# A change to a kernel

A Trainium2 kernel in Tile for eight cores. Each change is traced through the code before it is run; then its result is given, and at the end why.

## The kernel

This version passes the check below.

~~~python
import numpy as np
import ml_dtypes
import concourse.bass as bass
import concourse.tile as tile
from concourse import mybir
F32 = mybir.dt.float32
F32R = mybir.dt.float32r
F16 = mybir.dt.float16
BF = mybir.dt.bfloat16
ACTF = mybir.ActivationFunctionType
ALU = mybir.AluOpType
AX = mybir.AxisListType
NB = 4
D = 256
S = 256
EPS = 1e-5
def input_shard_spec():
    mesh = ("core_a", "core_b", "hbm")
    return {"x": (mesh, None, None), "cond_1024": (mesh, None)}
def _tables():
    inv = 1.0 / (10000.0 ** (np.arange(0, 16, 2, dtype=np.float32) / 16.0))
    t = np.arange(S, dtype=np.float32)
    f = np.outer(inv.astype(np.float32), t).astype(np.float32)
    cos, sin = np.cos(f), np.sin(f)
    cos16 = np.concatenate([cos, cos], 0)
    sin16 = np.concatenate([sin, -sin], 0)
    rope = np.stack([np.tile(cos16, (8, 1)), np.tile(sin16, (8, 1))], 1)
    p = np.arange(128)
    odd = (p % 32) // 16
    mask = np.zeros((128, 4), np.float32)
    mask[:, 0] = odd == 0
    mask[:, 1] = odd == 1
    mask[:, 2] = (p % 32 == 16) | (p % 32 == 17)
    mask[:, 3] = (p % 32 == 0) | (p % 32 == 1)
    ident = np.eye(128, dtype=np.float32)
    swap = ident[(p // 16) * 16 + (p % 16 + 8) % 16]
    mats = np.stack([ident] + [m * (odd == e)[None, :] for e in range(2) for m in (ident, swap)], 1)
    return rope.astype(np.float32), mask, mats
def kernel(tc: tile.TileContext, ins: dict, outs: list) -> None:
    nc = tc.nc
    rope_np, mask_np, mats_np = _tables()
    rope_d = nc.inline_tensor(np.ascontiguousarray(rope_np), name="rope_tab")
    mask_d = nc.inline_tensor(np.ascontiguousarray(mask_np), name="mask_tab")
    mats_d = nc.inline_tensor(np.ascontiguousarray(mats_np).astype(ml_dtypes.bfloat16), name="mats_tab")
    import contextlib
    with contextlib.ExitStack() as es:
        cp = es.enter_context(tc.sbuf_pool(name="const", bufs=1))
        wk_ = es.enter_context(tc.sbuf_pool(name="work", bufs=2))
        w12 = es.enter_context(tc.sbuf_pool(name="work12", bufs=12))
        w3 = es.enter_context(tc.sbuf_pool(name="work3", bufs=3))
        w4 = es.enter_context(tc.sbuf_pool(name="work4", bufs=4))
        w1b = es.enter_context(tc.sbuf_pool(name="work1", bufs=1))
        pg = es.enter_context(tc.psum_pool(name="pg", bufs=3))
        po = es.enter_context(tc.psum_pool(name="po", bufs=1))
        ps1 = es.enter_context(tc.psum_pool(name="ps1", bufs=2))
        ps2 = es.enter_context(tc.psum_pool(name="ps2", bufs=2))
        def const(shape, dt, name):
            return cp.tile(shape, dt, name=name)
        def g(shape, dt, name):
            return pg.tile(shape, dt, name=name, tag="g")
        V, A, P, T = nc.vector, nc.scalar, nc.gpsimd, nc.tensor
        warm = const([128, 512], BF, "warm")
        V.memset(warm[:], 0.0)
        def wtile(name, kc, n):
            return const([128, kc, n], BF, name)
        def wload(t, name, eng):
            eng.dma_start(out=t[:], in_=ins[name][:, :].rearrange("(c p) o -> p c o", p=128))
        xs = const([128, 2 * NB, D], BF, "xs")
        mats = const([128, 5, 128], BF, "mats")
        ident = mats[:, 0, :]
        mask = const([128, 4], F32, "mask")
        rope = const([128, 2, S], F32, "rope")
        w1 = [wtile(f"w1_{n}", 2, 256) for n in range(2)]
        w2 = [wtile(f"w2_{n}", 2, 512) for n in range(2)]
        wq, wk, wv, wo = (wtile(n, 2, 256) for n in ("wq", "wk", "wv", "wo"))
        wg, wu = (wtile(n, 2, 1024) for n in ("wg", "wu"))
        wd = wtile("wd", 8, 256)
        wgn, wbn, wpn = (wtile(n, 2, 256) for n in ("wgn", "wbn", "wpn"))
        wqkv = const([128, 2, 3, D], BF, "wqkv")
        bqkv = const([128, 2, 3], BF, "bqkv")
        R0 = const([10, D], BF, "R0")
        R1 = const([11, D], BF, "R1")
        def xload(eng, b):
            eng.dma_start(out=xs[:, 2 * b:2 * b + 2, :], in_=ins["x"][b].rearrange("(q p) d -> p q d", p=128))
        def rload(eng, R, k, name, n=1):
            eng.dma_start(out=R[k:k + n, :], in_=ins[name][:].rearrange("(k d) -> k d", k=n))
        nc.sync.dma_start(out=R0[0:4, :], in_=ins["cond_1024"][:, :])
        rload(nc.scalar, R0, 4, "L0_cond_t1_b1")
        nc.gpsimd.dma_start(out=mats[:], in_=mats_d[:, :, :])
        wload(w1[0], "L0_cond_t1_w1", nc.sync)
        xload(nc.scalar, 0)
        rload(nc.gpsimd, R0, 5, "L0_cond_t1_b2", 2)
        rload(nc.scalar, R0, 7, "L0_cond_w_norm1")
        rload(nc.gpsimd, R0, 8, "L0_cond_bq")
        rload(nc.gpsimd, R0, 9, "L0_cond_bk")
        wload(wq, "L0_cond_wq", nc.sync)
        wload(w2[0], "L0_cond_t1_w2", nc.sync)
        wload(wk, "L0_cond_wk", nc.scalar)
        nc.gpsimd.dma_start(out=mask[:], in_=mask_d[:, :])
        nc.scalar.dma_start(out=rope[:], in_=rope_d[:, :, :])
        wload(wv, "L0_cond_wv", nc.sync)
        for b in range(1, NB):
            xload(nc.sync, b)
        R1ROWS = {}
        k = 0
        for nm, n in (("L0_cond_t2_b1", 1), ("L0_cond_t2_b2", 2), ("L0_cond_w_norm2", 1), ("L0_cond_bv", 1), ("L0_cond_bo", 1),
                      ("L1_cond_ln_g", 1), ("L1_cond_ln_b", 1), ("L1_cond_bg", 1), ("L1_cond_bb", 1), ("L1_cond_bp", 1)):
            R1ROWS[nm[8:]] = k
            rload(nc.gpsimd, R1, k, nm, n)
            k += n
        wload(wo, "L0_cond_wo", nc.sync)
        wload(w1[1], "L0_cond_t2_w1", nc.sync)
        wload(w2[1], "L0_cond_t2_w2", nc.sync)
        wload(wg, "L0_cond_w_gate", nc.sync)
        wload(wu, "L0_cond_w_up", nc.sync)
        wload(wd, "L0_cond_w_down", nc.sync)
        nc.sync.dma_start(out=wqkv[:], in_=ins["L1_cond_Wqkv"][:, :].rearrange("(c p j) i -> p c j i", p=128, j=3))
        wload(wgn, "L1_cond_Wg", nc.sync)
        wload(wbn, "L1_cond_Wb", nc.sync)
        wload(wpn, "L1_cond_Wp", nc.sync)
        nc.gpsimd.dma_start(out=bqkv[:], in_=ins["L1_cond_bqkv"][:].rearrange("(c p j) -> p c j", p=128, j=3))
        nhalf = const([128, 2], F32, "nhalf")
        V.memset(nhalf[:], -0.5)
        def rstd(out, var):
            V.tensor_scalar(out=out, in0=var, scalar1=EPS, scalar2=None, op0=ALU.add)
            P.tensor_tensor(out=out, in0=out, in1=nhalf[:, 0:1], op=ALU.pow)
        ones = const([1, 128], BF, "ones")
        V.memset(ones[:], 1.0)
        msts = []
        for i in range(2):
            m = const([128, 2, 4, 64], BF, f"mst{i}")
            P.memset(m[:], 0.0)
            msts.append(m)
        vxs = []
        for i in range(NB):
            vx = const([128, 2, 16, 18], F16, f"vx{i}")
            P.memset(vx[:], 1.0)
            vxs.append(vx)
        ident16 = const([128, 128], F16, "ident16")
        matr = const([128, 5, 128], F32R, "matr")
        identr = matr[:, 0, :]
        RT0 = const([128, 2, 10], BF, "RT0")
        RT1 = const([128, 2, 11], BF, "RT1")
        def cols(R, RT, n):
            pr = g([128, 2, 12], BF, "pr")
            for c in range(2):
                T.transpose(pr[:, c, 0:n], R[:, 128 * c:128 * c + 128], ident[0:n, 0:n])
            V.tensor_copy(out=RT[:], in_=pr[:, :, 0:n])
        cols(R0, RT0, 10)
        cT = RT0[:, :, 0:4]
        b1 = [RT0[:, :, 4], None]
        b2 = [RT0[:, :, 5:7], None]
        wn = [RT0[:, :, 7], None]
        bq, bk = RT0[:, :, 8], RT0[:, :, 9]
        def r1c(nm):
            return RT1[:, :, R1ROWS[nm]]
        def to_r(src, nm, eng, perm=False):
            t = const([128, 2, 256], F32R, nm)
            if not perm:
                if eng is A:
                    A.copy(out=t[:], in_=src[:])
                else:
                    eng.tensor_copy(out=t[:], in_=src[:])
            else:
                o = t[:].rearrange("p c (h t e) -> p (c h) t e", t=2, e=8)
                s_ = src[:].rearrange("p c (h t e) -> p (c h) t e", t=2, e=8)
                for k in range(2):
                    eng.tensor_copy(out=o[:, :, k, :], in_=s_[:, :, 1 - k, :])
            return t
        r1 = const([128, 8], F32, "r1")
        sq = const([128, 8], F32, "sq")
        dhi = const([128, 8, 128], BF, "dhi")
        dlo = const([128, 8, 128], BF, "dlo")
        def stat0(b):
            stat0a(b)
            stat0b(b)
        def stat0a(b):
            t0 = 2 * b
            for t in (t0, t0 + 1):
                junk = wk_.tile([128, D], F32, name="junk")
                A.activation(junk[:], xs[:, t, :], ACTF.Square, accum_out=sq[:, t:t + 1])
            V.tensor_scalar(out=r1[:, t0:t0 + 2], in0=sq[:, t0:t0 + 2], scalar1=1.0 / D, scalar2=EPS, op0=ALU.mult, op1=ALU.add)
            P.tensor_tensor(out=r1[:, t0:t0 + 2], in0=r1[:, t0:t0 + 2], in1=nhalf[:, 0:2], op=ALU.pow)
        def stat0b(b):
            for t in (2 * b, 2 * b + 1):
                V.tensor_scalar(out=dhi[:, t, :], in0=ident, scalar1=r1[:, t:t + 1], scalar2=None, op0=ALU.mult)
                V.scalar_tensor_tensor(out=dlo[:, t, :], in0=ident, scalar=r1[:, t:t + 1], in1=dhi[:, t, :], op0=ALU.mult, op1=ALU.subtract)
        stat0(0)
        V.tensor_copy(out=matr[:], in_=mats[:])
        wq_r = to_r(wq, "wq_r", A)
        wk_r = to_r(wk, "wk_r", A)
        wv_r = to_r(wv, "wv_r", A)
        bcol = const([128, 2, 2], F32, "bcol")
        for i, bb_ in enumerate((bq, bk)):
            V.tensor_copy(out=bcol[:, i, :], in_=bb_)
        ada = []
        def cond0(n):
            z = g([128, 2, NB], F32, f"z{n}")
            for oc in range(2):
                for kc in range(2):
                    T.matmul(z[:, oc, :], w1[n][:, kc, 128 * oc:128 * oc + 128], cT[:, kc, :], start=kc == 0, stop=kc == 1)
            z2 = const([128, 2, NB], F32, f"z2{n}")
            V.tensor_tensor(out=z2[:], in0=z[:], in1=b1[n].unsqueeze(2).to_broadcast([128, 2, NB]), op=ALU.add)
            th = const([128, 2, NB], F32, f"th{n}")
            A.activation(th[:], z2[:], ACTF.Tanh, scale=0.5)
            yield
            h2 = const([128, 2, NB], F32, f"h2{n}")
            V.scalar_tensor_tensor(out=h2[:], in0=th[:], scalar=1.0, in1=z2[:], op0=ALU.add, op1=ALU.mult)
            hh = const([128, 2, 2, NB], BF, f"hh{n}")
            h3 = const([128, 2, NB], F32, f"h3{n}")
            V.tensor_copy(out=hh[:, :, 0, :], in_=h2[:])
            V.tensor_tensor(out=h3[:], in0=h2[:], in1=hh[:, :, 0, :], op=ALU.subtract)
            V.tensor_copy(out=hh[:, :, 1, :], in_=h3[:])
            yield
            ss = g([128, 4, NB], F32, f"ss{n}")
            for oc in range(4):
                for j, (kc, hl) in enumerate([(0, 0), (0, 1), (1, 0), (1, 1)]):
                    T.matmul(ss[:, oc, :], w2[n][:, kc, 128 * oc:128 * oc + 128], hh[:, kc, hl, :], start=j == 0, stop=j == 3)
            sb = const([128, 4, NB], F32, f"sb{n}")
            for k in range(2):
                V.scalar_tensor_tensor(out=sb[:, 2 * k:2 * k + 2, :], in0=ss[:, 2 * k:2 * k + 2, :], scalar=0.5, in1=b2[n][:, :, k].unsqueeze(2).to_broadcast([128, 2, NB]), op0=ALU.mult, op1=ALU.add)
            a = const([128, 2, NB], F32, f"a{n}")
            V.scalar_tensor_tensor(out=a[:], in0=sb[:, 0:2, :], scalar=1.0, in1=wn[n].unsqueeze(2).to_broadcast([128, 2, NB]), op0=ALU.add, op1=ALU.mult)
            ada.append((a, sb))
            yield
        for _ in cond0(0):
            pass
        def fold_row(bias_cols, w, brow, nm):
            pr = g([1, D], F32, nm + "p")
            T.matmul(pr[:], bias_cols[:, 0:1], w[:, 0, :], start=True, stop=False)
            T.matmul(pr[:], bias_cols[:, 1:2], w[:, 1, :], start=False, stop=False)
            T.matmul(pr[:], ident[0:11, brow:brow + 1], R1[:], start=False, stop=True)
            row = const([1, D], F16, nm)
            V.tensor_copy(out=row[:], in_=pr[:])
            return row
        rows_ = {}
        def prep_l0():
            cols(R1, RT1, 11)
            b1[1] = r1c("t2_b1")
            k = R1ROWS["t2_b2"]
            b2[1] = RT1[:, :, k:k + 2]
            wn[1] = r1c("w_norm2")
            P.tensor_copy(out=ident16[:], in_=ident)
            yield
            yield from cond0(1)
            rows_[0] = fold_row(r1c("bv"), wo, R1ROWS["bo"], "row0")
            yield
        L1 = {}
        def prep_l1():
            def tr(src_fn, nm, eng, scale=None):
                dst = const([128, 2, 256], BF, nm)
                pt = g([128, 2, 256], BF, nm + "p")
                for kc in range(2):
                    for oc in range(2):
                        T.transpose(pt[:, kc, 128 * oc:128 * oc + 128], src_fn(oc)[:, 128 * kc:128 * kc + 128], ident)
                if scale is not None:
                    V.tensor_scalar(out=dst[:], in0=pt[:], scalar1=scale, scalar2=None, op0=ALU.mult)
                elif eng is A:
                    A.copy(out=dst[:], in_=pt[:])
                else:
                    V.tensor_copy(out=dst[:], in_=pt[:])
                return dst
            for j, nm in enumerate(("wqT", "wkT", "wvT")):
                L1[nm] = tr(lambda oc, j=j: wqkv[:, oc, j, :], nm, A)
                yield
            L1["wpT"] = tr(lambda oc: wpn[:, oc, :], "wpT", V, 1.0 / 16.0)
            yield
            wgT = tr(lambda oc: wgn[:, oc, :], "wgT", A)
            yield
            wbT = tr(lambda oc: wbn[:, oc, :], "wbT", A)
            yield
            gp = g([128, 2, 2, NB], F32, "gp")
            for i, w in enumerate((wgT, wbT)):
                for oc in range(2):
                    for kc in range(2):
                        T.matmul(gp[:, i, oc, :], w[:, kc, 128 * oc:128 * oc + 128], cT[:, kc, :], start=kc == 0, stop=kc == 1)
            def bc(nm):
                return r1c(nm).unsqueeze(2).to_broadcast([128, 2, NB])
            gb = const([128, 2, 2, NB], F32, "gb")
            V.tensor_tensor(out=gb[:, 0], in0=gp[:, 0], in1=bc("bg"), op=ALU.add)
            V.tensor_tensor(out=gb[:, 1], in0=gp[:, 1], in1=bc("bb"), op=ALU.add)
            Ac = const([128, 2, NB], F32, "Ac")
            Bc = const([128, 2, NB], F32, "Bc")
            V.tensor_tensor(out=Ac[:], in0=gb[:, 0], in1=bc("ln_g"), op=ALU.mult)
            V.tensor_tensor(out=Bc[:], in0=gb[:, 0], in1=bc("ln_b"), op=ALU.mult)
            V.tensor_tensor(out=Bc[:], in0=Bc[:], in1=gb[:, 1], op=ALU.add)
            L1["A"], L1["B"] = Ac, Bc
            yield
            def sel(nm):
                k = R1ROWS[nm]
                return ident[0:11, k:k + 1].to_broadcast([11, 128])
            lnp = g([128, 2, D], F32, "lnp")
            for i, nm in enumerate(("ln_g", "ln_b")):
                T.matmul(lnp[:, i, :], sel(nm), R1[:], start=True, stop=True)
            lnb = const([128, 2, D], F32, "lnb")
            A.copy(out=lnb[:], in_=lnp[:])
            At = const([128, NB, D], F32, "At")
            Bt = const([128, NB, D], F32, "Bt")
            L1["At"], L1["Bt"] = At, Bt
            for b in range(NB):
                pb = g([128, 2, D], F32, "pb")
                for i, (w, nm) in enumerate(((wgT, "bg"), (wbT, "bb"))):
                    for kc in range(2):
                        T.matmul(pb[:, i, :], cT[:, kc, b:b + 1].to_broadcast([128, 128]), w[:, kc, :], start=kc == 0, stop=False)
                    T.matmul(pb[:, i, :], sel(nm), R1[:], start=False, stop=True)
                gbt = wk_.tile([128, 2, D], F32, name="gbt")
                A.copy(out=gbt[:], in_=pb[:])
                P.tensor_tensor(out=At[:, b, :], in0=gbt[:, 0, :], in1=lnb[:, 0, :], op=ALU.mult)
                P.tensor_tensor(out=Bt[:, b, :], in0=gbt[:, 0, :], in1=lnb[:, 1, :], op=ALU.mult)
                P.tensor_tensor(out=Bt[:, b, :], in0=gbt[:, 1, :], in1=Bt[:, b, :], op=ALU.add)
                yield
            L1["row"] = fold_row(bqkv[:, :, 2], L1["wpT"], R1ROWS["bp"], "row1")
            qb = const([128, 2, 2], F32, "qb")
            for i in range(2):
                V.tensor_copy(out=qb[:, i, :], in_=bqkv[:, :, i])
            L1["qb"] = qb
            yield
        WARM = 0
        st8 = {}
        def s1_pair(l, b, c, qt, rp):
            u = st8[l, b]
            if ("negm", c) not in u:
                u["negm", c] = wk_.tile([128, 2, 4, 2], F32, name="negm")
            mms, fins = [], []
            for r in (2 * rp, 2 * rp + 1):
                s1 = ps1.tile([128, 2, S], F32, name="s1")
                for _ in range(WARM):
                    T.matmul(s1[:].rearrange("p a b -> p (a b)"), warm[:, 0:128], warm[:], start=True, stop=True)
                mms.append([lambda r=r, f=f, s1=s1: T.matmul(s1[:, f, :], u["qm"][32 * r:32 * r + 32, c, 1 - f, 128 * qt:128 * qt + 128],
                                                            u["ka"][32 * r:32 * r + 32, c, 1 - f, :], start=True, stop=True) for f in range(2)])
                fins.append(lambda r=r, s1=s1: V.tensor_reduce(out=u["negm", c][:, qt, r, :], in_=s1[:], axis=AX.X, op=ALU.max, negate=True))
            return mms, fins
        def mx_split(l, b, c):
            u = st8[l, b]
            mst, negm = msts[c], u["negm", c]
            V.tensor_copy(out=mst[:, :, :, 0:34:33], in_=negm[:])
            V.tensor_tensor(out=mst[:, :, :, 2:36:33], in0=negm[:], in1=mst[:, :, :, 0:34:33], op=ALU.subtract)
        def mx_qa(l, b, c):
            u = st8[l, b]
            mst = msts[c]
            mT = g([128, 2, S], F32, "mT")
            idq = identr if l == 0 else ident
            for e in range(2):
                T.matmul(mT[:, e, :], idq, u["qm"][:, c, e, :], start=True, stop=False)
                for qt in range(2):
                    T.matmul(mT[:, e, 128 * qt:128 * qt + 128], mst[:, qt, :, :].rearrange("p r (k f) -> p f (r k)", f=2)[:, 1 - e, :],
                             ident, start=False, stop=qt == 1)
            qa = wk_.tile([128, 2, S], F32R if l == 0 else BF, name=f"qa{l}")
            A.copy(out=qa[:], in_=mT[:])
            u["qa", c] = qa
        def s2_pair(l, b, c, kc, rp):
            u = st8[l, b]
            qa = u["qa", c]
            mms, fins = [], []
            for r in (2 * rp, 2 * rp + 1):
                s2 = ps2.tile([128, 2, S], F32, name="s2")
                mms.append([lambda r=r, e=e, s2=s2: T.matmul(s2[:, e, :], u["ka"][32 * r:32 * r + 32, c, e, 128 * kc:128 * kc + 128],
                                                            qa[32 * r:32 * r + 32, e, :], start=True, stop=True) for e in range(2)])
                def fin(r=r, s2=s2):
                    pt = w12.tile([128, 2, S], F16, name="pt")
                    A.activation(pt[:], s2[:], ACTF.Exp, scale=0.25 if l == 0 else 1.0)
                    u["pt", r, kc] = pt
                fins.append(fin)
            return mms, fins
        def pv_pair(l, b, c, rp):
            u = st8[l, b]
            if rp == 0:
                u["O"] = po.tile([128, 2, 8, 18], F32, name="O")
            O = u["O"]
            for r in (2 * rp, 2 * rp + 1):
                for e in range(2):
                    h = 2 * r + e
                    for qt in range(2):
                        for kc in range(2):
                            T.matmul(O[:, qt, h, 0:17], u["pt", r, kc][:, e, 128 * qt:128 * qt + 128],
                                     u["vx"][:, kc, 8 * c + h, 0:17], start=kc == 0, stop=kc == 1)
            if rp == 1:
                if c == 0:
                    u["at"] = wk_.tile([128, 2, D], F16, name="at")
                rz = wk_.tile([128, 2, 8], F32, name="rz")
                V.reciprocal(out=rz[:], in_=O[:, :, :, 16])
                V.tensor_tensor(out=u["at"][:, :, 128 * c:128 * c + 128].rearrange("p q (h d) -> p q h d", d=16),
                                in0=O[:, :, :, 0:16], in1=rz[:].unsqueeze(3).to_broadcast([128, 2, 8, 16]), op=ALU.mult)
        def attn_T(l, b):
            at = st8[l, b]["at"]
            aT = wk_.tile([128, 2, S], F16, name="aT")
            pT = g([128, 2, S], F16, "pT")
            for fc in range(2):
                for qt in range(2):
                    T.transpose(pT[:, fc, 128 * qt:128 * qt + 128], at[:, qt, 128 * fc:128 * fc + 128], ident16[:])
            A.copy(out=aT[:], in_=pT[:])
            st8[l, b]["aT"] = aT
        x1 = const([128, 8, D], F32, "x1")
        def out_proj(aT, w, row):
            wp = g([128, 2, D], F32, "wp")
            for qt in range(2):
                for kc in range(2):
                    T.matmul(wp[:, qt, :], aT[:, kc, 128 * qt:128 * qt + 128], w[:, kc, :], start=kc == 0, stop=False)
                T.matmul(wp[:, qt, :], ones[:], row[:], start=False, stop=True)
            return wp
        def l0_pre(b):
            a, sb = ada[0]
            px = g([128, 2, S], F32, "px")
            for fc in range(2):
                for qt in range(2):
                    t = 2 * b + qt
                    T.matmul(px[:, fc, 128 * qt:128 * qt + 128], xs[:, t, 128 * fc:128 * fc + 128], dhi[:, t, :], start=True, stop=False)
                    T.matmul(px[:, fc, 128 * qt:128 * qt + 128], xs[:, t, 128 * fc:128 * fc + 128], dlo[:, t, :], start=False, stop=True)
            nx = wk_.tile([128, 2, S], F32R, name="nx")
            for fc in range(2):
                A.activation(nx[:, fc, :], px[:, fc, :], ACTF.Identity, scale=a[:, fc, b:b + 1], bias=sb[:, 2 + fc, b:b + 1])
            yield
            tts = []
            for i, w in enumerate((wq_r, wk_r)):
                pq = g([128, 2, S], F32, "pq")
                for oc in range(2):
                    for kc in range(2):
                        T.matmul(pq[:, oc, :], w[:, kc, 128 * oc:128 * oc + 128], nx[:, kc, :], start=kc == 0, stop=kc == 1)
                tt = wk_.tile([128, 2, 2, S], F32R, name="tt")
                for j in range(2):
                    for oc in range(2):
                        V.scalar_tensor_tensor(out=tt[:, j, oc, :], in0=pq[:, oc, :], scalar=bcol[:, i, oc:oc + 1], in1=rope[:, j, :], op0=ALU.add, op1=ALU.mult)
                tts.append(tt)
                yield
            qk = []
            for i in range(2):
                m = (w3 if i else wk_).tile([128, 2, 2, S], F32R, name=f"qkm{i}")
                for e in range(2):
                    pm = g([128, 2, S], F32, "pm")
                    for j in range(2):
                        T.matmul(pm[:], matr[:, 1 + 2 * e + j, :], tts[i][:, j, :, :], start=j == 0, stop=j == 1)
                    if i == 0:
                        A.copy(out=m[:, :, e, :], in_=pm[:])
                    else:
                        A.activation(m[:, :, e, :], pm[:], ACTF.Identity, bias=mask[:, 2 + e:3 + e])
                qk.append(m)
                yield
            pv = g([128, 2, D], F32, "pv")
            for qt in range(2):
                for kc in range(2):
                    T.matmul(pv[:, qt, :], nx[:, kc, 128 * qt:128 * qt + 128], wv_r[:, kc, :], start=kc == 0, stop=kc == 1)
            vx = vxs[b]
            A.copy(out=vx[:, :, :, 0:16], in_=pv[:].rearrange("p q (h d) -> p q h d", d=16))
            st8[0, b] = dict(qm=qk[0], ka=qk[1], vx=vx)
            yield
        def l0_post(b):
            attn_T(0, b)
            yield
            aT = st8[0, b]["aT"]
            wp = g([128, 2, D], F32, "wp")
            for qt in range(2):
                T.matmul(wp[:, qt, :], ident, xs[:, 2 * b + qt, :], start=True, stop=False)
                for kc in range(2):
                    T.matmul(wp[:, qt, :], aT[:, kc, 128 * qt:128 * qt + 128], wo[:, kc, :], start=False, stop=False)
                T.matmul(wp[:, qt, :], ones[:], rows_[0][:], start=False, stop=True)
            A.copy(out=x1[:, 2 * b:2 * b + 2, :], in_=wp[:])
            sq2 = wk_.tile([128, 2], F32, name="sq2")
            for qt in range(2):
                junk = wk_.tile([128, D], F32, name="junk")
                A.activation(junk[:], x1[:, 2 * b + qt, :], ACTF.Square, accum_out=sq2[:, qt:qt + 1])
            P.tensor_scalar(out=sq2[:], in0=sq2[:], scalar1=1.0 / D, scalar2=EPS, op0=ALU.mult, op1=ALU.add)
            P.tensor_tensor(out=sq2[:], in0=sq2[:], in1=nhalf[:], op=ALU.pow)
            xn = wk_.tile([128, 2, D], F16, name="xn2")
            for qt in range(2):
                P.tensor_scalar(out=xn[:, qt, :], in0=x1[:, 2 * b + qt, :], scalar1=sq2[:, qt:qt + 1], scalar2=None, op0=ALU.mult)
            st8[0, b]["xn"] = xn
            yield
        def transposed(xn, dst, off, a, s_):
            pT = g([128, 2, S], F16, "pT")
            for fc in range(2):
                for qt in range(2):
                    T.transpose(pT[:, fc, 128 * qt:128 * qt + 128], xn[:, qt, 128 * fc:128 * fc + 128], ident16[:])
            for fc in range(2):
                A.activation(dst[:, fc, off:off + 256], pT[:, fc, :], ACTF.Identity, scale=a[fc], bias=s_[fc])
        def ffn(b):
            a, sb = ada[1]
            n2 = wk_.tile([128, 2, S], F16, name="n2")
            transposed(st8[0, b]["xn"], n2, 0, [a[:, fc, b:b + 1] for fc in range(2)], [sb[:, 2 + fc, b:b + 1] for fc in range(2)])
            yield "gelu"
            gu = wk_.tile([128, 8, S], BF, name="gu")
            gts = []
            for f in range(0, 8, 2):
                pgt = g([128, 2, S], F32, "pgt")
                for k in range(2):
                    for kc in range(2):
                        T.matmul(pgt[:, k, :], wg[:, kc, 128 * (f + k):128 * (f + k) + 128], n2[:, kc, :], start=kc == 0, stop=kc == 1)
                gt = w4.tile([128, 2, S], F16, name="gt")
                A.activation(gt[:], pgt[:], ACTF.Gelu)
                gts.append(gt)
            yield
            for f in range(0, 8, 2):
                pu = g([128, 2, S], F32, "pu")
                for k in range(2):
                    for kc in range(2):
                        T.matmul(pu[:, k, :], wu[:, kc, 128 * (f + k):128 * (f + k) + 128], n2[:, kc, :], start=kc == 0, stop=kc == 1)
                V.tensor_tensor(out=gu[:, f:f + 2, :], in0=pu[:], in1=gts[f // 2][:], op=ALU.mult)
                if f % 4 == 2:
                    yield
            pd = g([128, 2, D], F32, "pd")
            for qt in range(2):
                for f in range(8):
                    T.matmul(pd[:, qt, :], gu[:, f, 128 * qt:128 * qt + 128], wd[:, f, :], start=f == 0, stop=f == 7)
            V.tensor_tensor(out=x1[:, 2 * b:2 * b + 2, :], in0=pd[:], in1=x1[:, 2 * b:2 * b + 2, :], op=ALU.add)
            yield
        def ln_stats(src, t):
            mv = wk_.tile([128, 2, 2], F32, name="mv")
            for qt in range(2):
                st = wk_.tile([128, 6], F32, name="st")
                V.bn_stats(out=st[:], in_=src[:, t + qt, :])
                V.bn_aggr(out=mv[:, qt, :], in_=st[:])
            P.tensor_scalar(out=mv[:, :, 1], in0=mv[:, :, 1], scalar1=EPS, scalar2=None, op0=ALU.add)
            P.tensor_tensor(out=mv[:, :, 1], in0=mv[:, :, 1], in1=nhalf[:], op=ALU.pow)
            return mv
        def l1_pre(b):
            xn = wk_.tile([128, 2, D], F16, name="xn")
            mv = ln_stats(x1, 2 * b)
            for qt in range(2):
                P.tensor_scalar(out=xn[:, qt, :], in0=x1[:, 2 * b + qt, :], scalar1=mv[:, qt, 0:1], scalar2=mv[:, qt, 1:2], op0=ALU.subtract, op1=ALU.mult)
            yield
            yield
            hT = wk_.tile([128, 2, S], F16, name="hT")
            transposed(xn, hT, 0, [L1["A"][:, fc, b:b + 1] for fc in range(2)], [L1["B"][:, fc, b:b + 1] for fc in range(2)])
            yield
            fulls = []
            for i, w in enumerate((L1["wqT"], L1["wkT"])):
                pq = g([128, 2, S], F32, "pq")
                for oc in range(2):
                    for kc in range(2):
                        T.matmul(pq[:, oc, :], w[:, kc, 128 * oc:128 * oc + 128], hT[:, kc, :], start=kc == 0, stop=kc == 1)
                full = wk_.tile([128, 2, S], BF, name=f"qkf{i}")
                for oc in range(2):
                    A.activation(full[:, oc, :], pq[:, oc, :], ACTF.Identity, bias=L1["qb"][:, i, oc:oc + 1])
                fulls.append(full)
            yield
            pv = g([128, 2, D], F32, "pv")
            for qt in range(2):
                for kc in range(2):
                    T.matmul(pv[:, qt, :], hT[:, kc, 128 * qt:128 * qt + 128], L1["wvT"][:, kc, :], start=kc == 0, stop=kc == 1)
            vx = vxs[b]
            A.copy(out=vx[:, :, :, 0:16], in_=pv[:].rearrange("p q (h d) -> p q h d", d=16))
            qk = []
            for i in range(2):
                m = (w3 if i else wk_).tile([128, 2, 2, S], BF, name=f"qkb{i}")
                for e in range(2):
                    if i == 0:
                        V.tensor_scalar(out=m[:, :, e, :], in0=fulls[i][:], scalar1=mask[:, e:e + 1], scalar2=None, op0=ALU.mult)
                    else:
                        V.tensor_scalar(out=m[:, :, e, :], in0=fulls[i][:], scalar1=mask[:, e:e + 1], scalar2=mask[:, 2 + e:3 + e], op0=ALU.mult, op1=ALU.add)
                qk.append(m)
            st8[1, b] = dict(qm=qk[0], ka=qk[1], vx=vx)
            yield
        def l1_post(b):
            last = b == NB - 1
            attn_T(1, b)
            yield
            wp = out_proj(st8[1, b]["aT"], L1["wpT"], L1["row"])
            h1 = wk_.tile([128, 2, D], F32, name="h1")
            V.tensor_tensor(out=h1[:], in0=wp[:], in1=x1[:, 2 * b:2 * b + 2, :], op=ALU.add)
            yield
            mine = wk_.tile([128, 2, D], BF, name="mine")
            mv = ln_stats(h1, 0)
            for qt in range(2):
                u = wk_.tile([128, D], F32, name="u")
                w_ = wk_.tile([128, D], F32, name="w_")
                P.tensor_tensor(out=u[:], in0=h1[:, qt, :], in1=L1["Bt"][:, b, :], op=ALU.add)
                if last:
                    V.scalar_tensor_tensor(out=w_[:], in0=h1[:, qt, :], scalar=mv[:, qt, 0:1], in1=L1["At"][:, b, :], op0=ALU.subtract, op1=ALU.mult)
                    V.scalar_tensor_tensor(out=mine[:, qt, :], in0=w_[:], scalar=mv[:, qt, 1:2], in1=u[:], op0=ALU.mult, op1=ALU.add)
                else:
                    P.tensor_scalar(out=w_[:], in0=h1[:, qt, :], scalar1=mv[:, qt, 0:1], scalar2=mv[:, qt, 1:2], op0=ALU.subtract, op1=ALU.mult)
                    P.tensor_tensor(out=w_[:], in0=w_[:], in1=L1["At"][:, b, :], op=ALU.mult)
                    P.tensor_tensor(out=mine[:, qt, :], in0=w_[:], in1=u[:], op=ALU.add)
            ev = w1b.tile([128, 8, 2 * D], BF, name="every")
            with tc.collective(replica_groups=[list(range(8))], shared_outs=[ev[:]], sems=1) as cc:
                (recv,) = cc.sems
                inc = cc.remote_dma_broadcast_einops(ev[:], mine[:].rearrange("p q d -> p (q d)"), remote_sem=recv, repeat="R p f -> S p R f")
                cc.wait_inc(recv, inc, acquire=[ev[:]])
            ov = outs[0][:, :, :].rearrange("(r b) (q p) d -> b q p r d", b=NB, p=128)
            for qt in range(2):
                nc.sync.dma_start(out=ov[b, qt], in_=ev[:, :, D * qt:D * qt + D])
            yield
        def late_stats():
            for b in range(1, NB):
                stat0a(b)
                yield
                stat0b(b)
        units = [(l, b, c) for l in range(2) for b in range(NB) for c in range(2)]
        fill = [
            ("st", 0, None, late_stats), ("pl0", 1, None, prep_l0), ("pre01", 2, None, lambda: l0_pre(1)), ("pl1", 6, None, prep_l1),
            ("pre02", 10, None, lambda: l0_pre(2)), ("pre03", 18, None, lambda: l0_pre(3)),
        ]
        for b in range(NB):
            fill.append((f"post0{b}", 0, 2 * b + 2, lambda b=b: l0_post(b)))
            fill.append((f"ffn{b}", 0, f"post0{b}", lambda b=b: ffn(b)))
            fill.append((f"pre1{b}", 8 * b + 24, f"ffn{b}", lambda b=b: l1_pre(b)))
            if b < NB - 1:
                fill.append((f"post1{b}", 0, 2 * b + 10, lambda b=b: l1_post(b)))
        ready = {"post0": 3, "ffn": 0, "pre": 0}
        for _ in l0_pre(0):
            pass
        LAG = 6
        N = len(units) * 4
        def main():
            live, started, over = [], set(), {}
            h = 0
            pvq = []
            pv_done = 0
            qa_next = 0
            split_done = 0
            left = []
            gs = 0
            gelu_at = -9
            busy = False
            while h < N or pvq or live:
                for f in fill:
                    nm, st, need, fn = f
                    if nm in started or gs < st:
                        continue
                    if isinstance(need, int) and pv_done < need:
                        continue
                    if isinstance(need, str) and (need not in over or gs < over[need] + (2 if need[:4] == "post" else 1)):
                        continue
                    if nm[:3] == "ffn" and busy:
                        continue
                    started.add(nm)
                    if nm[:3] == "ffn":
                        busy = True
                    live.append([nm, fn()])
                u1 = gs // 4
                if gs < N and gs % 8 == 0 and gs:
                    nm = f"pre{units[u1][0]}{units[u1][1]}"
                    while nm not in over:
                        assert nm in started, nm
                        f = [f for f in live if f[0] == nm][0]
                        for _ in f[1]:
                            pass
                        live.remove(f)
                        over[nm] = gs
                n2 = 0
                if gs != gelu_at and h < N and h // 4 < qa_next and (gs >= N or h // 4 <= u1 - 1):
                    n2 = 1
                    if gs - LAG > h and gs % 2 and (h + 1) // 4 < qa_next:
                        n2 = 2
                sec = []
                for k in range(n2):
                    if h < N:
                        j = h % 4
                        sec.append(s2_pair(*units[h // 4], j // 2, j % 2))
                        if j >= 2:
                            pvq.append((gs + 1, h // 4, j - 2))
                        last_rp = j % 2
                        h += 1
                fst = None
                if gs < N:
                    if gs % 4 == 0:
                        left = [(0, 0), (0, 1), (1, 0), (1, 1)]
                    pick = next((x for x in left if sec and x[1] != (h - len(sec)) % 2), left[0])
                    left.remove(pick)
                    fst = s1_pair(*units[u1], *pick)
                both = ([fst] if fst else []) + sec[:1]
                for k in range(2):
                    for mms, _ in both:
                        for m in mms:
                            m[k]()
                for mms, _ in sec[1:]:
                    for k in range(2):
                        for m in mms:
                            m[k]()
                for _, fins in both + sec[1:]:
                    for fn in fins:
                        fn()
                if gs < N and gs % 4 == 3:
                    mx_split(*units[u1])
                    split_done = u1 + 1
                elif qa_next < split_done and qa_next <= h // 4 + 1:
                    mx_qa(*units[qa_next])
                    qa_next += 1
                while pvq and pvq[0][0] <= gs:
                    _, u, rp = pvq.pop(0)
                    pv_pair(*units[u], rp)
                    if rp == 1:
                        pv_done = u + 1
                for f in list(live):
                    try:
                        if next(f[1]) == "gelu":
                            gelu_at = gs + 1
                    except StopIteration:
                        live.remove(f)
                        over[f[0]] = gs
                        if f[0][:3] == "ffn":
                            busy = False
                gs += 1
            assert len(started) == len(fill)
        with tc.manual_schedule(engines={mybir.EngineType.PE, mybir.EngineType.Activation, mybir.EngineType.DVE}):
            main()
            for _ in l1_post(3):
                pass
~~~

## The check

Each version is built for the chip and then run in the instruction-level simulator with its race detector on. The run must end, and the outputs must be finite and agree with the reference within bounds. A version can fail by a data race, a semaphore race, a deadlock, NaN or inf, wrong values, a read of memory that it has not written, or a refusal by the build. The simulator fills memory that was never written with NaN and refuses most reads of bytes that still belong to an earlier tile. Tile gives a tile its slot at its first write; tiles of one tag take their slots in the order in which the code first writes them, while other ready work may be reordered; a deadlock over slots is found when the kernel is built.

## Change 1, to the kernel above

~~~diff
--- before.py
+++ after.py
@@ -50,9 +50,9 @@
         w3 = es.enter_context(tc.sbuf_pool(name="work3", bufs=3))
         w4 = es.enter_context(tc.sbuf_pool(name="work4", bufs=4))
         w1b = es.enter_context(tc.sbuf_pool(name="work1", bufs=1))
-        pg = es.enter_context(tc.psum_pool(name="pg", bufs=3))
+        pg = es.enter_context(tc.psum_pool(name="pg", bufs=2))
         po = es.enter_context(tc.psum_pool(name="po", bufs=1))
-        ps1 = es.enter_context(tc.psum_pool(name="ps1", bufs=2))
+        ps1 = es.enter_context(tc.psum_pool(name="ps1", bufs=3))
         ps2 = es.enter_context(tc.psum_pool(name="ps2", bufs=2))
         def const(shape, dt, name):
             return cp.tile(shape, dt, name=name)
@@ -91,8 +91,8 @@
         xload(nc.scalar, 0)
         rload(nc.gpsimd, R0, 5, "L0_cond_t1_b2", 2)
         rload(nc.scalar, R0, 7, "L0_cond_w_norm1")
-        rload(nc.gpsimd, R0, 8, "L0_cond_bq")
-        rload(nc.gpsimd, R0, 9, "L0_cond_bk")
+        rload(nc.scalar, R0, 8, "L0_cond_bq")
+        rload(nc.scalar, R0, 9, "L0_cond_bk")
         wload(wq, "L0_cond_wq", nc.sync)
         wload(w2[0], "L0_cond_t1_w2", nc.sync)
         wload(wk, "L0_cond_wk", nc.scalar)
@@ -101,14 +101,14 @@
         wload(wv, "L0_cond_wv", nc.sync)
         for b in range(1, NB):
             xload(nc.sync, b)
+        wload(wo, "L0_cond_wo", nc.sync)
         R1ROWS = {}
         k = 0
         for nm, n in (("L0_cond_t2_b1", 1), ("L0_cond_t2_b2", 2), ("L0_cond_w_norm2", 1), ("L0_cond_bv", 1), ("L0_cond_bo", 1),
                       ("L1_cond_ln_g", 1), ("L1_cond_ln_b", 1), ("L1_cond_bg", 1), ("L1_cond_bb", 1), ("L1_cond_bp", 1)):
             R1ROWS[nm[8:]] = k
-            rload(nc.gpsimd, R1, k, nm, n)
+            rload(nc.sync, R1, k, nm, n)
             k += n
-        wload(wo, "L0_cond_wo", nc.sync)
         wload(w1[1], "L0_cond_t2_w1", nc.sync)
         wload(w2[1], "L0_cond_t2_w2", nc.sync)
         wload(wg, "L0_cond_w_gate", nc.sync)
@@ -129,12 +129,12 @@
         msts = []
         for i in range(2):
             m = const([128, 2, 4, 64], BF, f"mst{i}")
-            P.memset(m[:], 0.0)
+            V.memset(m[:], 0.0)
             msts.append(m)
         vxs = []
         for i in range(NB):
             vx = const([128, 2, 16, 18], F16, f"vx{i}")
-            P.memset(vx[:], 1.0)
+            V.memset(vx[:], 1.0)
             vxs.append(vx)
         ident16 = const([128, 128], F16, "ident16")
         matr = const([128, 5, 128], F32R, "matr")
@@ -410,30 +410,32 @@
             for fc in range(2):
                 A.activation(nx[:, fc, :], px[:, fc, :], ACTF.Identity, scale=a[:, fc, b:b + 1], bias=sb[:, 2 + fc, b:b + 1])
             yield
+            qk = [(w3 if i else wk_).tile([128, 2, 2, S], F32R, name=f"qkm{i}") for i in range(2)]
             tts = []
-            for i, w in enumerate((wq_r, wk_r)):
+            for oc in range(2):
                 pq = g([128, 2, S], F32, "pq")
-                for oc in range(2):
+                tt = wk_.tile([128, 2, 2, S], F32R, name="tt")
+                for i, w in enumerate((wq_r, wk_r)):
                     for kc in range(2):
-                        T.matmul(pq[:, oc, :], w[:, kc, 128 * oc:128 * oc + 128], nx[:, kc, :], start=kc == 0, stop=kc == 1)
-                tt = wk_.tile([128, 2, 2, S], F32R, name="tt")
-                for j in range(2):
-                    for oc in range(2):
-                        V.scalar_tensor_tensor(out=tt[:, j, oc, :], in0=pq[:, oc, :], scalar=bcol[:, i, oc:oc + 1], in1=rope[:, j, :], op0=ALU.add, op1=ALU.mult)
+                        T.matmul(pq[:, i, :], w[:, kc, 128 * oc:128 * oc + 128], nx[:, kc, :], start=kc == 0, stop=kc == 1)
+                    for j in range(2):
+                        V.scalar_tensor_tensor(out=tt[:, i, j, :], in0=pq[:, i, :], scalar=bcol[:, i, oc:oc + 1], in1=rope[:, j, :], op0=ALU.add, op1=ALU.mult)
                 tts.append(tt)
                 yield
-            qk = []
-            for i in range(2):
-                m = (w3 if i else wk_).tile([128, 2, 2, S], F32R, name=f"qkm{i}")
-                for e in range(2):
+            for oc in range(2):
+                for i in range(2):
                     pm = g([128, 2, S], F32, "pm")
-                    for j in range(2):
-                        T.matmul(pm[:], matr[:, 1 + 2 * e + j, :], tts[i][:, j, :, :], start=j == 0, stop=j == 1)
+                    for e in range(2):
+                        for j in range(2):
+                            T.matmul(pm[:, e, :], matr[:, 1 + 2 * e + j, :], tts[oc][:, i, j, :], start=j == 0, stop=j == 1)
                     if i == 0:
-                        A.copy(out=m[:, :, e, :], in_=pm[:])
+                        A.copy(out=qk[i][:, oc, :, :], in_=pm[:])
+                    elif b == 0:
+                        A.activation(qk[i][:, oc, 0, :], pm[:, 0, :], ACTF.Identity, bias=mask[:, 2:3])
+                        V.tensor_scalar(out=qk[i][:, oc, 1, :], in0=pm[:, 1, :], scalar1=mask[:, 3:4], scalar2=None, op0=ALU.add)
                     else:
-                        A.activation(m[:, :, e, :], pm[:], ACTF.Identity, bias=mask[:, 2 + e:3 + e])
-                qk.append(m)
+                        for e in range(2):
+                            A.activation(qk[i][:, oc, e, :], pm[:, e, :], ACTF.Identity, bias=mask[:, 2 + e:3 + e])
                 yield
             pv = g([128, 2, D], F32, "pv")
             for qt in range(2):
@@ -487,6 +489,8 @@
                 gt = w4.tile([128, 2, S], F16, name="gt")
                 A.activation(gt[:], pgt[:], ACTF.Gelu)
                 gts.append(gt)
+                if f == 2:
+                    yield "gelu"
             yield
             for f in range(0, 8, 2):
                 pu = g([128, 2, S], F32, "pu")
@@ -570,7 +574,7 @@
                     P.tensor_scalar(out=w_[:], in0=h1[:, qt, :], scalar1=mv[:, qt, 0:1], scalar2=mv[:, qt, 1:2], op0=ALU.subtract, op1=ALU.mult)
                     P.tensor_tensor(out=w_[:], in0=w_[:], in1=L1["At"][:, b, :], op=ALU.mult)
                     P.tensor_tensor(out=mine[:, qt, :], in0=w_[:], in1=u[:], op=ALU.add)
-            ev = w1b.tile([128, 8, 2 * D], BF, name="every")
+            ev = wk_.tile([128, 8, 2 * D], BF, name="every")
             with tc.collective(replica_groups=[list(range(8))], shared_outs=[ev[:]], sems=1) as cc:
                 (recv,) = cc.sems
                 inc = cc.remote_dma_broadcast_einops(ev[:], mine[:].rearrange("p q d -> p (q d)"), remote_sem=recv, repeat="R p f -> S p R f")
~~~

### Trace

1. The diff in order:
   - PSUM pools: `pg` goes from 3 to 2 buffers and `ps1` from 2 to 3.
   - The `bq` and `bk` rows of `R0` are loaded on the scalar queue.
   - The `wo` load moves earlier, and the ten `R1` loads go to the sync queue.
   - The `mst` and `vx` memsets move from GpSimd to Vector.
   - `l0_pre`: `pq`, `tt` and `pm` are now indexed per `oc`, the `qkm` tiles are made early, and for `b == 0` one add goes to Vector.
   - `ffn`: an extra `yield "gelu"` after `f == 2`.
   - `ev` moves from the one-buffer pool to `wk_` with two.

2. PSUM space. Each tag `g` tile is at most 2·256·4 = 2048 bytes, one bank; `s1` and `s2` are the same and `O` is 2·8·18·4 = 1152 bytes. The banks come to 2+1+3+2 = 8, which is all of PSUM.

3. Is a third `g` tile ever live? `px` is read into `nx` before its yield. `pq`, `pm`, `pv`, `wp`, `pgt`, `pu`, `pd`, `pT`, `mT`, `pb` and `lnp` are each written and evacuated before any yield. No generator holds a `g` tile across a yield, so two slots only shorten the overlap. `s1` gains a slot and cannot lose.

4. Loads. `R0[8]`, `R0[9]` and all `R1` rows keep their row numbers and sources. Can HWDGE carry them, since the Trainium skill allows a casting DMA only from GpSimd? `L0_cond_t1_b1` and `L0_cond_w_norm1` already go on scalar into the same BF tile, and `L1_cond_Wqkv` on sync into BF. The drawn dtype of the L1 vectors is not printed, but nothing marks them as different. The `cols` transposes depend on the tiles, so a queue change leaves no unordered read.

5. Memsets. Vector may write BF and F16 in SBUF. `vx` column 16 still gets 1.0, and later copies write only 0:16. The `mst` zeros precede `mx_split` on the same tile, and dependencies are tracked.

6. `l0_pre` indices. Formerly, for each `i`, `tt[:, j, oc]` fed `m[:, oc, e]` through `matr[1+2e+j]`. Now `tts[oc][:, i, j, :]` feeds `pm[:, e, :]`, and that goes to `qk[i][:, oc, e, :]`. At `oc=1, i=1, e=0`, weight columns 128:256 of `wk_r`, bias `bcol[:,1,1]` and `matr[1]`, `matr[2]` give `qk[1][:,1,0]`, as before. For i=0, `qk[0][:, oc, :, :]` is [128,2,256] against `pm` [128,2,256].

7. Do the two groups in one bank clear each other? For `pm`, e=0 runs start then stop, and only then does e=1 start; its clear affects bits, not data, and e=0 adds nothing later. In `pq` the i=0 group is complete before i=1 starts. This closes.

8. Bank access by two engines. In `pq`, Vector reads `pq[:,0]` while PE would write `pq[:,1]`; for `b == 0`, ACT reads `pm[:,0]` and Vector `pm[:,1]`. The skill makes any such pair a collision, reads included. Both are accesses to one tile, and Tile orders same-bank accesses of different engines within a tensor. PE then waits for Vector, which waits only on earlier work, so no cycle. The Vector add has one PSUM input, a [P,1] F32 scalar and an F32R SBUF output, which is legal.

9. Slots of `tt` and `qkm`. Two `tt` tiles are live at once, and there are two slots. `qkm1` is now first written one step earlier, at the fourth `next`. For b=3, started at gs 18, that is gs 21, and its slot (3 buffers) needs all `s2` of batch 0, so h ≥ 8. By hand: `mx_qa(0)` runs at gs 4, h becomes 1 at gs 5, 4 at gs 8, 8 at gs 12. `qkm0` for b=2 is first written at gs 13; its predecessor's last reader, `mx_qa(1)`, runs at gs 8. For b=3 it is gs 21, against `mx_qa(3)` at gs 16. All precede.

10. The extra gelu yield. `ffn` now ends six gs after its start, and two gs have no `s2`. `ffn0` starts at gs 18, so 19 and 20 stall with h=14; gs 21 takes two pairs. `ffn0` is over at 24 and `pre10` starts at 25, needed at 32. Unit 3 finishes at gs 21, `post01` starts at 23, `ffn1` at 27 and is over at 33, so `pre11` starts at 34, needed at 40. Unit 5 finishes at 31, `ffn2` starts at 37 and is over at 43, `pre12` starts at 44, needed at 48. `ffn3` waits for `busy`, starts at 44, is over at 50, and `pre13` starts at 51, needed at 56. `assert nm in started` holds each time; `pre12` may be drained at 48.

11. Does the larger lag break the ring of `mst` or `pt`? h stays within about 9 of gs. `mx_qa(u)` needs h//4 ≥ u−1 and must precede `mx_split(u+2)` at gs 4u+11; h = 4u−4 is reached by about 4u+5. `qa` has two slots, and the test `qa_next <= h // 4 + 1` releases the old one first. `pt`: 8 of a unit plus 4 of the next is 12, its slot count, before the queued `pv_pair` frees 8. `qkb1` for b=3, near gs 55, needs h ≥ 40, reached by about 46.

12. SBUF, in bytes per partition. Constants come to about 84,800 (largest: `wg`/`wu` 8192, `At`/`Bt` 8192, `x1` 8192, `wq_r`..`wv_r` 6144, six transposed weights 6144, `vx` 4608). `wk_` without `ev` is 36,064 × 2 = 72,128. `pt` is 12,288, `w3` 12,288 + 6,144, `gt` 4,096, `ev` 8·512·2·2 = 16,384. The sum is about 208,150, against about 208 KiB by the skill's size table. It fits with about 4.7 KiB left.

13. `ev` in two slots. Each collective declares `shared_outs=[ev[:]]`, waits with its own `recv` and acquires `ev` before the output DMA reads it. Every core runs the same slot order. Alternation leaves more time before reuse; the collective's handshake itself is not printed.

14. Weighing: no step reached a fault. The riskiest new access is the ACT and Vector read of one `pm` bank, closed by same-bank ordering within a tile; the space margin and the two-slot `ev` are the residual doubts. The forecast is a pass.

Verdict before the run: it passes the check (chance of passing: 85 in 100).

### Result

The version produced NaN or inf.

~~~text
concourse.bass_interp.WorkerFailure: Worker process crashed during simulation: 1 (exit code 1), 2 (exit code 1), 3 (exit code 1), 4 (exit code 1), 5 (exit code 1), 6 (exit code 1), 7 (exit code 1), 8 (exit code 1)
Worker 1 raised bass_rust.NonfiniteError: rz_1929 has 4048 nonfinite elements, 12.353515625%
(The other workers' errors are in this exception's `raised`, and on stderr.)
~~~

## Trying a fix

The message reports 4048 nonfinite elements, 12.35%, in `rz_1929`: reciprocals of softmax sums. The second `yield "gelu"` removes two s2 steps per `ffn`, which shifts the two-pair catch-ups. At gs 33, h goes 26 to 28 (unit 6, j=2,3). At gs 34, unit 7's j=0 stores `u["pt", r, kc]` before the queued `pv_pair` of unit 6. Both units share `st8[0, 3]`, and the key lacks `c`, so rp 0 mixes unit 7's kc=0 weights with unit 6's kc=1. With peaked weights, a quarter of half the heads, 12.5%, can sum to zero; likely this rz. Gs 43 (units 8, 9) and gs 49/50 (10, 11) repeat the slip. Adding `c` to the key at store and read cures all three and keeps the yield.

~~~diff
--- before.py
+++ after.py
@@ -360,5 +360,5 @@
                     pt = w12.tile([128, 2, S], F16, name="pt")
                     A.activation(pt[:], s2[:], ACTF.Exp, scale=0.25 if l == 0 else 1.0)
-                    u["pt", r, kc] = pt
+                    u["pt", c, r, kc] = pt
                 fins.append(fin)
             return mms, fins
@@ -373,5 +373,5 @@
                     for qt in range(2):
                         for kc in range(2):
-                            T.matmul(O[:, qt, h, 0:17], u["pt", r, kc][:, e, 128 * qt:128 * qt + 128],
+                            T.matmul(O[:, qt, h, 0:17], u["pt", c, r, kc][:, e, 128 * qt:128 * qt + 128],
                                      u["vx"][:, kc, 8 * c + h, 0:17], start=kc == 0, stop=kc == 1)
             if rp == 1:
~~~

Each `pv_pair` now reads its own unit's tiles, whatever pair count a step has. The tiles live longer: at gs 34, eight of unit 6 and two of unit 7 make ten of twelve slots; at gs 43 it is eight. No slot deadlock should follow, and no space is added. `mst`, `qa` and `negm` keep their order by the same count. The residual risk is the two-slot `ev`, which the early failure may have hidden. Chance of passing: 88 in 100.

The patched version passed the check.

The run confirms that carrying `c` in the `pt` key cures the fault, with the shifted stalls and double steps kept and twelve slots enough. It does not show which `pv_pair` gave the reported `rz`, and the three places were not tested apart. The two-slot `ev` passed. One sentence before the patch is wrong: the second `yield "gelu"` removes one further s2 step per `ffn`, and the two yields together remove two. The patch adds no order and gives up no part of the change; the patched version was not run on a chip.

## Why change 1 failed

The build emits whatever tile a dictionary key names at that moment. Both units of a batch share `st8[l, b]`, and in each step every `fin` stores its tile before the `pvq` loop emits the reads that are due. A key without `c` is therefore safe only while a unit's queued `pv_pair` comes before the same-`r` stores of its batch's second unit. The earlier stall pattern protected it: the double step at gs 29 ended unit 5, whose successor has another dictionary. A chip would be harmed too: by the code, the emitted matmuls read the wrong tile.

The trace in hindsight. Step 11 went wrong: "`pt`: 8 of a unit plus 4 of the next is 12, its slot count, before the queued `pv_pair` frees 8." It counted slots and assumed that each `pv_pair` still finds its own tiles by name. The key `u["pt", r, kc]`, the shared dictionary and the order of `fins` before the `pvq` loop were all printed.

Step 10 ran the schedule but recorded only the double step at gs 21. That one ends unit 3, and unit 4 has another dictionary, so it is harmless. The double steps at gs 31 and 33 follow from the same arithmetic and were not worked out.

The first kernel has the same key. Its steps after gs 29 were not hand-run here, but that kernel passed. Step 14's "no step reached a fault" rested on these gaps. Its two residual doubts, the space margin and the two-slot `ev`, did not fail the patched version.

To carry over. When a change adds stalls to a build-time schedule with catch-up steps, replay the steps and check that each dictionary key still names the producer's tile when its queued consumer is emitted. Enough slots do not show this.
